# A change to a kernel

A Trainium2 kernel in raw Bass. Each change is traced through the code before it is run; then its result is given, and at the end why.

## The inputs

From the reference program:

~~~python
kernel_name = 'mk_adaln_d1_jaxref_r8_2cc42c'
~~~

The reference program's inputs, by name, type and shape:

~~~text
L0_attn_x: float32 [4, 512, 128]
L0_attn_Wq: float32 [128, 128]
L0_attn_bq: float32 [128]
L0_attn_Wk: float32 [128, 128]
L0_attn_bk: float32 [128]
L0_attn_Wv: float32 [128, 128]
L0_attn_bv: float32 [128]
L0_attn_Wo: float32 [128, 128]
L0_attn_bo: float32 [128]
L0_ffn_Wm: float32 [128, 128]
L0_ffn_bm: float32 [128]
L0_ffn_expert_emb: float32 [16, 16]
L0_ffn_W1: float32 [16, 16, 64]
L0_ffn_b1: float32 [16, 64]
L0_ffn_W2: float32 [16, 64, 16]
L0_ffn_b2: float32 [16, 16]
L0_ffn_Wo: float32 [128, 128]
L0_ffn_bo: float32 [128]
L0_c: float32 [4, 128]
L0_wmod: float32 [128, 768]
~~~

## The kernel

This version passes the check below. Parts that the changes do not touch are left out, as marked.

~~~python
from contextlib import ExitStack
import numpy as np
import concourse.bass as bass
from concourse import mybir
ALU = mybir.AluOpType
ACT = mybir.ActivationFunctionType
AX = mybir.AxisListType
BF16 = mybir.dt.bfloat16
F32 = mybir.dt.float32
P = 128
NB, T, D = 4, 512, 128
TT = T // P
NH, HS = 16, 8
NR = HS // 2
NP = NH // 2
BLK = 64
NS = T // BLK
NG = 2
GP = NP // NG
VW = P // GP
FH, FD, NE, FI = 8, 16, 16, 64
# ... lines 22 to 29 left out
PARTS_R = (0, 1, 2, 0, 1, 0)
# ... lines 31 to 43 left out
LN_LINKS, ROPE_LINKS, SHIFT_LINKS, NORM_LINKS, SPLIT_LINKS, ROUTE_LINKS = 7, 4, 4, 2, 3, (0, 5, 10, 14)
# ... lines 45 to 59 left out
STEPS = [(2 * q + hp, half) for q in range(FH // 4) for half in range(2) for hp in range(2)]
EH = NEP // 2
UNITS = NG * NU + len(STEPS) * EH
RING = 8
CONSUMED = NG * NSS + 2 * len(STEPS)
GMS = 2 * FH
HALVES = 2 * len(STEPS)
MAXIMA = [[("max", g, u) for u in range(len(MAX_UNITS))] for g in range(NG)]
MAXIMA = MAXIMA[0] + MAXIMA[1][:6] + [("mT", 0)] + MAXIMA[1][6:] + [("mT", 1)]
CHUNKS = {}
for t in range(2, HALVES + 1):
    CHUNKS[t] = MAXIMA[(len(MAXIMA) - 1) * (t - 2) // (HALVES - 1):(len(MAXIMA) - 1) * (t - 1) // (HALVES - 1)]
CHUNKS[HALVES + 1] = MAXIMA[-1:]
CB0_AT = HALVES - 2
CB0_LATE, CB1_EARLY = HALVES - 1, HALVES - 1
# ... lines 75 to 77 left out
UNITS0 = [[("max", g, u) for u in range(len(MAX_UNITS))] for g in range(NG)]
# ... lines 79 to 81 left out
def slots():
    order = [("early", k) for k in range(2)]
    late = []
    for g in range(NG):
        for i in range(NSS):
            order += [(part, g, u) for u in range(NU) if SCORE_UNITS[u][0] == i and (g or u >= EARLY) for part in ("half", "scores")]
# ... lines 88 to 91 left out
def columns_of(slot):
    if slot[0] == "early":
        return EARLY * T
    if slot[0] in ("half", "scores"):
# ... lines 96 to 107 left out
def opening():
    def ahead(uses):
        return [("second", use) for use in uses]
    parts = [PREPARE + ["v"] + ahead(PREPARE), ALONE]
    parts += [[use if phase == "first" else (phase, use) for uses in WOVEN.values() for phase, use in uses]]
    parts[2] += ahead(["v", ("oT", 0), ("oT", 1)])
    parts += [ahead(LEFT[:-2]), ahead(LEFT[-2:])]
# ... lines 115 to 128 left out
for t in range(2, HALVES + 2):
    MIDDLE += ["cb0"] * (t == CB0_AT) + CHUNKS[t]
MIDDLE += ["cb1", "fo"]
MISC = {("first", 0): OPENING, ("loop", 0): MIDDLE, ("loop", 1): MIDDLE,
# ... lines 133 to 137 left out
for phase, uses in MISC.items():
# ... lines 139 to 141 left out
SOFT, EXPERT = NG * NU, len(STEPS) * EH
CONSUMER = {"softmax": [u // NU * NSS + SCORE_UNITS[u % NU][0] for u in range(SOFT)],
            "experts": [2 * (u // EH) + 1 for u in range(EXPERT)]}
GROUPS = {"softmax": NG * NSS, "experts": 2 * len(STEPS)}
assert SOFT % 2 == 0 and EXPERT % 2 == 0
def softmax_at(m, turn=None):
    if turn is None and m == 0:
        return 0, 0, None
    b = m - 1 if turn is None else turn
    return UNITS * b + SOFT, CONSUMED * b + GROUPS["softmax"], "experts"
def experts_at(b, last=False):
    if last:
        return UNITS * b + SOFT, CONSUMED * b + GROUPS["softmax"], "experts"
    return UNITS * b + 2 * SOFT, CONSUMED * b + 2 * GROUPS["softmax"], "softmax"
# ... lines 156 to 159 left out
K_BLOCKS = [(c, a, j) for c, j in enumerate(PARTS_R) for a in range(2)]
STACKED = {"k_dense": 16 * NC, "q_block0": 16 * len(Q_BLOCKS[0]), "q_block1": 16 * len(Q_BLOCKS[1]), "q_dense": 16 * NC, "k_block": 32 * NC}
FROM_SCALAR = 3
ENDS = [("", slice(0, T // 2), slice(0, TT // 2)), ("+", slice(T // 2, T), slice(TT // 2, TT))]
CREDIT = {
    "misc_read": 2, "ring_read": 2, "nm_ready": NG,
    "k_dense_stacked": STACKED["k_dense"], "q_block0_stacked": 0, "q_block1_stacked": STACKED["q_block1"], "q_dense_stacked": STACKED["q_dense"],
    "k_block_stacked": 0, "shift_stacked0": 96,
    "shift_stacked1": 96, "t_stacked": 16 * NC, "gm_ready0": GMS // 2, "gm_ready1": GMS // 2, "biased": GMS // 2, "stored": 16,
}
def build(nc, x, pack_a, pack_b, pack_c, w1_rows, shift_ones, out):
    with ExitStack() as ctx:
        def sb(name, shape, dt=F32):
            return ctx.enter_context(nc.sbuf_tensor(name, shape, dt))
        big = ctx.enter_context(nc.psum_tensor("big", [P, 4, T], F32))
# ... lines 175 to 184 left out
        xs = sb("xs", [P, NB, TT, D])
# ... lines 186 to 188 left out
        minus_half = sb("minus_half", [P, TT])
# ... lines 190 to 201 left out
        stats = sb("stats", [P, 2, TT, 6])
        mean = sb("mean", [P, 2, TT])
        var = sb("var", [P, 2, TT])
        rpow = sb("rpow", [P, 2, TT])
        rtmp = sb("rtmp", [P, 2, TT])
        rstd = sb("rstd", [P, 2, TT])
        xn = sb("xn", [P, TT, D])
# ... lines 209 to 218 left out
        mx = sb("mx", [P, NG, GP, NS])
        nm = sb("nm", [GP * NS, NG, 3, P], BF16)
        nmr = sb("nmr", [GP * NS, P])
        ring = sb("ring", [P, RING, 2 * T])
        osb = sb("osb", [P, T])
        rden = sb("rden", [P, NG, TT * GP, 2])
        y = sb("y", [P, TT, NG, GP, 2, HS])
        yT = sb("yT", [P, T])
        xb = sb("xb", [P, TT, D])
        x1 = sb("x1", [P, TT, D])
        x1b = sb("x1b", [P, TT, D])
# ... lines 230 to 233 left out
        lg = sb("lg", [P, TT * FH, NE])
        ex = sb("ex", [P, TT * FH, NE])
        first = sb("first", [P, TT * FH, NE])
        second = sb("second", [P, TT * FH, NE])
        top = sb("top", [P, TT * FH])
        tot = sb("tot", [P, TT * FH])
        rtot = sb("rtot", [P, TT * FH])
# ... lines 241 to 249 left out
        osum_of = [t.rearrange("p (t h) e -> p t (h e)", t=TT) for t in lg_of]
# ... lines 251 to 261 left out
        w1p = gm[:, 6, :].bitcast(BF16)
        s = {n: ctx.enter_context(nc.semaphore(n)) for n in (
            "a_loaded", "b_loaded", "c_loaded", "x0_loaded", "x1_loaded", "x_loaded", "w1_loaded", "ones_loaded",
            "nought_ready", "zeroed", "cleared", "k_block_cleared", "spare_cleared", "mod_linked", "marks", "tabled", "shapes_ready", "exp_ready", "abs_ready", "sil_ready", "mod_ready",
            "gates_filled", "setup_link", "modb_ready", "w1_ready", "summed", "rows_cleared", "tokens_one",
            "var_ready", "pow_ready", "xn_ready", "out_gates", "w1_rounded", "w1_less", "expert_gates", "xb_ready", "x1b_ready",
            "misc_filled", "misc_read", "ring_filled", "ring_read", "consumed", "acc_read",
# ... lines 269 to 275 stand in the diff
            if here[0] in HOSTS:
                host = HOSTS[here[0]]
                return MISC_START[host] + MISC[host].index((here[0], name))
            return MISC_START[here] + MISC[here].index(name)
        def bank(here, name):
            n = use_of(here, name)
            if here[0] in ("first", "second"):
# ... lines 283 to 285 left out
        def wait_bank_free(eng, here, name):
            if here[0] in ("first", "second"):
                before = OPENING_PREVIOUS[use_of(here, name)]
                if before is not None:
                    eng.wait_ge(s["misc_read"], before + 1 + CREDIT["misc_read"])
# ... lines 291 to 294 left out
        def wait_read(eng, here, name):
            eng.wait_ge(s["misc_read"], use_of(here, name) + 1 + CREDIT["misc_read"])
        def wait_stacked(eng, stack, b):
            name = f"{stack}_stacked"
            if isinstance(b, int) and b * STACKED[stack] + CREDIT[name] == 0:
                return
            eng.wait_ge(s[name], b * STACKED[stack] + CREDIT[name])
# ... lines 302 to 308 left out
        def wait_softmax_over(eng, m, turn=None):
            if turn is not None:
                wait_consumed(eng, softmax_at(None, turn), GROUPS["softmax"] - 1)
            elif m:
                wait_consumed(eng, softmax_at(m - 1), GROUPS["softmax"] - 1)
# ... lines 314 to 322 left out
        def shift_rows(eng, b, g, halves=range(2)):
            eng.wait_ge(s["nm_ready"], b * NG + g + 1 + CREDIT["nm_ready"])
            for a in halves:
                for j in range(3):
                    r = 3 * a + j
                    eng.dma_start(q_dense_of[b][r:r + 1, GP * g:GP * g + GP, :],
                                  nm[:, g, j, BLK * a:BLK * a + BLK]).then_inc(shift_stacked[g], 16)
# ... lines 330 to 342 left out
        def _(sp):
            xv = x.rearrange("b (t p) d -> p b t d", p=P)
            sp.dma_start(xs[:, 0], xv[:, 0]).then_inc(s["x0_loaded"], 16)
            sp.dma_start(cc[:, :], pack_c).then_inc(s["c_loaded"], 16)
            sp.dma_start(ca[:, :], pack_a).then_inc(s["a_loaded"], 16)
            sp.dma_start(xs[:, 1], xv[:, 1]).then_inc(s["x1_loaded"], 16)
            sp.dma_start(w1f, w1_rows).then_inc(s["w1_loaded"], 16)
            sp.dma_start(cb[:, :], pack_b).then_inc(s["b_loaded"], 16)
            for b in range(2, NB):
                sp.dma_start(xs[:, b], xv[:, b]).then_inc(s["x_loaded"], 16)
            for n in ("k_dense_stacked", "q_block1_stacked", "q_dense_stacked", "shift_stacked0", "shift_stacked1", "t_stacked", "stored"):
                sp.sem_inc(s[n], CREDIT[n])
# ... lines 355 to 375 left out
            def stack_shift(b, groups=range(NG)):
# ... lines 377 to 385 left out
            def spread_weights(here, slots=range(GMS)):
                wait_read(sp, here, "wT")
                for n in slots:
                    h, half = weighted(n)
                    r = 32 * (h // 2) + 2 * (h % 2) + half
                    src = wT[r:r + 29:4, :].unsqueeze(1).to_broadcast([NE // 2, FD, T])
                    sp.dma_start(gm[:, n, :], src).then_inc(w_spread[n], 16)
            def store(here, unit="fo", tiles=slice(0, TT)):
# ... lines 394 to 413 left out
            for b in range(NB - 2):
                here = ("loop", b)
# ... lines 416 to 425 left out
            sp.wait_ge(s["tail_ones"], 1)
# ... lines 427 to 434 left out
            sp.wait_ge(s["stored"], 16 * (NB - 1 + len(ENDS)) + CREDIT["stored"])
        @block.gpsimd
        def _(pool):
# ... lines 438 to 446 left out
            def rsqrt(n, norm):
                pool.wait_ge(s["var_ready"], n + 1)
                pool.tensor_tensor(rpow[:, norm, :], var[:, norm, :], minus_half[:, :], ALU.pow).then_inc(s["pow_ready"], 1)
            rsqrt(0, 0)
# ... lines 451 to 463 left out
            def stack_q(b):
# ... lines 465 to 468 left out
                if b > 1:
                    pool.wait_ge(s["t_stacked"], 16 * NC * (b - 1) + CREDIT["t_stacked"])
# ... lines 471 to 478 left out
            def k_blocks(b, blocks):
                for c, a, j in blocks:
                    block_diagonal(pool, k_block_of[b], c, a, j, 64, "k_block")
            def cut_weights(k):
# ... lines 483 to 486 left out
                pool.tensor_tensor(rounded, w1p, less, ALU.mult).then_inc(s["w1_less"], 1)
# ... lines 488 to 492 left out
            def fold_out(b, here=None):
# ... lines 494 to 496 left out
                pool.tensor_tensor(wog[:, :], B["woT"], gate[:, 0, b, :], ALU.mult).then_inc(ready, 1)
                pool.tensor_tensor(bog[:, :], B["bout"], gate[:, 0, b, :], ALU.mult).then_inc(ready, 1)
                pool.wait_ge(ready, 2 * b + 2)
                pool.tensor_tensor(xb[:, :, :], xs[:, b, :, :],
                                   bog[:, :].unsqueeze(1).to_broadcast([P, TT, D]), ALU.add).then_inc(s["xb_ready"], 1)
            def fold_experts(here):
                b = here[1]
                pool.wait_ge(s["misc_read"], MISC_START[here] + CREDIT["misc_read"])
                ready = s["expert_gates"]
                pool.tensor_tensor(bofg[:, :], B["bof"], gate[:, 1, b, :], ALU.mult).then_inc(ready, 1)
                for k in range(2):
                    pool.tensor_tensor(wofg[:, k, :], wof[:, k, :], gate[:, 1, b, :], ALU.mult).then_inc(ready, 1)
            def add_bias(here):
# ... lines 510 to 512 left out
                pool.tensor_tensor(x1b[:, :, :], x1[:, :, :],
                                   bofg[:, :].unsqueeze(1).to_broadcast([P, TT, D]), ALU.add).then_inc(s["x1b_ready"], 1)
            def experts_out(b, blocks=(), between={}):
                blocks = list(blocks)
                for n in range(1, GMS, 2):
                    pool.wait_ge(w_spread[n], 16 * b + 32)
                    pool.wait_ge(s["gm_ready1"], b * (GMS // 2) + n // 2 + GMS // 2)
                    wait_taken(pool, b, n)
                    pool.tensor_tensor(gm[:, n, :], biased[n // 2 % 2], gm[:, n, :], ALU.mult).then_inc(s["gm_ready1"], 1)
                    k_blocks(b + 2, blocks[:2])
                    del blocks[:2]
                    if n in (7, 9):
# ... lines 525 to 530 stand in the diff
                    pool.tensor_tensor(gm[:, h, :], gm[:, h, :], gm[:, 4 + h, :], ALU.add).then_inc(s["summed"], 1)
                    pool.wait_ge(s["summed"], 4 * b + h + 1)
            pool.sem_inc(s["gm_ready1"], CREDIT["gm_ready1"])
            rsqrt(1, 0)
            stack_q(0)
            rsqrt(2, 0)
            pool.wait_ge(s["ones_loaded"], 16)
# ... lines 538 to 541 left out
            k_blocks(0, K_BLOCKS)
# ... lines 543 to 547 left out
            k_blocks(1, K_BLOCKS)
# ... lines 549 to 561 left out
            pool.wait_ge(s["tokens_one"], 1)
            for b in range(NB - 2):
                here = ("loop", b)
                fold_experts(here)
                rsqrt(2 * b + 3, 1)
                wait_read(pool, here, "lg")
# ... lines 568 to 577 stand in the diff
            wait_read(pool, here, "lg")
            fold_out(NB - 1, here)
            add_bias(here)
            experts_out(NB - 2, between={5: lambda: rsqrt(2 * NB - 1, 1)})
            fold_experts(("last", NB - 1))
            add_bias(("tail", NB - 1))
# ... lines 584 to 586 left out
        def _(act):
            act.sem_inc(s["ring_read"], CREDIT["ring_read"])
            act.sem_inc(s["biased"], CREDIT["biased"])
# ... lines 590 to 594 left out
            act.activation(sil[:, 0, :], C["cT"], ACT.Exp, scale=-1.0).then_inc(s["exp_ready"], 1)
# ... lines 596 to 613 left out
            def transform(kind, phase, u, src, dst, func, scale):
                act.wait_ge(s["ring_filled"], phase[0] + u + 1)
                wait_slot_free(act, kind, phase, u)
                act.activation(dst, src, func, scale=scale).then_inc(s["ring_read"], 1)
            def turn(b, parts=range(3)):
                if 0 in parts:
                    for stack in ("q_block0", "q_block1", "k_block"):
# ... lines 621 to 625 left out
            def softmax(phase, between):
                for u in range(SOFT):
                    if u in between:
                        between[u]()
                    src = big[:, 2 * (u % 2):2 * (u % 2) + 2, :]
                    dst = ring[:, (phase[0] + u) % RING, :].rearrange("p (k w) -> p k w", k=2)
                    transform("softmax", phase, u, src, dst, ACT.Exp, SCALE)
            def take_sums(phase, groups=range(NG)):
# ... lines 634 to 636 left out
            def route(here):
                wait_read(act, here, "lg")
                act.activation(ex[:, :, :], lg_of[here[1]], ACT.Exp).then_inc(s["ex_ready"], 1)
            def load_table(func):
                act.activation(tabled[:, 0:1], minus_half[:, 0:1], func).then_inc(s["tabled"], 1)
            def add_bias(b, phase, n):
                _, half = weighted(n)
                wait_consumed(act, phase, n)
# ... lines 645 to 651 stand in the diff
                    src = big[:, 2 * (u % 2):2 * (u % 2) + 2, :]
                    dst = ring[:, (phase[0] + u) % RING, :].rearrange("p (k w) -> p k w", k=2)
                    if b == NB - 1 and u == EXPERT - 1:
                        for k in range(2):
                            transform("experts", phase, u, src[:, k], dst[:, k], ACT.Gelu, 1.0)
                    else:
                        transform("experts", phase, u, src, dst, ACT.Gelu, 1.0)
# ... lines 659 to 664 stand in the diff
                act.wait_ge(s["tabled"], k)
                load_table(func)
            def tail_route():
                change_table(2 * NB - 2, ACT.Exp)
                route(("tail", NB - 1))
                change_table(2 * NB - 1, ACT.Gelu)
            act.wait_ge(s["shapes_ready"], 1)
            load_table(ACT.Exp)
# ... lines 673 to 681 left out
            turn(1)
            softmax(softmax_at(0), {})
            take_sums(softmax_at(0))
            for b in range(NB - 2):
                softmax(softmax_at(None, b), {
                    TURN_AT[0]: lambda: turn(b + 2, [0]), TURN_AT[1]: lambda: turn(b + 2, [1]),
# ... lines 688 to 695 stand in the diff
            experts(NB - 2, experts_at(NB - 2), {2: lambda: take_sums(softmax_at(NB - 1), [1]), TAIL_ROUTE_AT: tail_route})
            experts(NB - 1, experts_at(NB - 1, last=True))
        @block.vector
        def _(dve):
            for n in ("misc_read", "nm_ready", "gm_ready0"):
                dve.sem_inc(s[n], CREDIT[n])
# ... lines 702 to 709 left out
            def route_links(b, part):
                done = [ROUTE_LINKS[part]]
                def link(ins):
                    done[0] += 1
                    assert done[0] <= ROUTE_LINKS[part + 1]
                    ins.then_inc(s["route_link"], 1)
                    dve.wait_ge(s["route_link"], b * ROUTE_LINKS[-1] + done[0])
# ... lines 717 to 723 left out
            def silu():
# ... lines 725 to 727 left out
                dve.tensor_tensor(sil[:, 2, :], sil[:, 0, :], C["cT"], ALU.mult).then_inc(s["sil_ready"], 1)
# ... lines 729 to 734 left out
            def fold_gates(k):
                dve.wait_ge(s["abs_ready"], 2 * k + 2)
                link(dve.tensor_scalar(graw[k], graw[k], 0.0, 2.0, ALU.is_ge, ALU.mult))
                link(dve.tensor_scalar(gabs[k], gabs[k], 0.25, None, ALU.max))
                link(dve.scalar_tensor_tensor(out=gate[:, k, :, :], in0=graw[k], scalar=-1.0, in1=gabs[k],
                                              op0=ALU.add, op1=ALU.mult))
            def pick_modulation(b, norm):
                dve.tensor_copy(modb[:, norm, :], mod[:, :, b]).then_inc(s["modb_ready"], 1)
            def statistics(src, b, n, norm, link):
                if b or norm:
                    pick_modulation(b, norm)
# ... lines 746 to 751 stand in the diff
                link(dve.scalar_tensor_tensor(out=var[:, norm, :], in0=dev_e, scalar=EPS * D, in1=dev_o,
                                              op0=ALU.add, op1=ALU.add))
                dve.tensor_scalar(mean[:, norm, :], mean[:, norm, :], 0.5, None, ALU.mult)
                link(dve.scalar_tensor_tensor(out=rtmp[:, norm, :], in0=rtmp[:, norm, :], scalar=0.25, in1=rtmp[:, norm, :],
                                              op0=ALU.mult, op1=ALU.mult))
# ... lines 757 to 762 stand in the diff
                link(dve.scalar_tensor_tensor(out=rtmp[:, norm, :], in0=rtmp[:, norm, :], scalar=-0.5, in1=var[:, norm, :],
# ... lines 764 to 773 stand in the diff
                wait_filled(dve, here, unit)
                dve.tensor_scalar(dst[:, :], bank(here, unit), scale, shift, ALU.mult, ALU.add).then_inc(s["misc_read"], 1)
            def cut(src, parts, link, done, halves=(0, 1)):
                if 0 in halves:
                    link(dve.tensor_copy(parts[0][:, :], src))
                    link(dve.tensor_tensor(rest[:, :], src, parts[0][:, :], ALU.subtract))
                if 1 in halves:
                    link(dve.tensor_copy(parts[1][:, :], rest[:, :]))
                    dve.tensor_tensor(parts[2][:, :], rest[:, :], parts[1][:, :], ALU.subtract).then_inc(s[done], 1)
            def rotate(here, b):
                link = links("rope_link", ROPE_LINKS, b)
                wait_filled(dve, here, "ue")
                dve.scalar_tensor_tensor(out=rot[:, :], in0=bank(here, "ue"), scalar=A["be"], in1=A["cos"],
                                         op0=ALU.add, op1=ALU.mult).then_inc(s["misc_read"], 1)
                wait_filled(dve, here, "uo")
                dve.scalar_tensor_tensor(out=rest[:, :], in0=bank(here, "uo"), scalar=A["bd"], in1=A["sin"],
                                         op0=ALU.add, op1=ALU.mult).then_inc(s["misc_read"], 1)
                wait_read(dve, here, "uo")
                link(dve.tensor_tensor(rot[:, :], rot[:, :], rest[:, :], ALU.subtract))
            def cut_rotated(b, half=None):
                if half != 1:
                    for stack in ("k_dense", "q_dense"):
# ... lines 796 to 800 left out
            def values(here, b, turn=None):
                wait_softmax_over(dve, b, turn)
                wait_filled(dve, here, "v")
                src = bank(here, "v").rearrange("q (s p d) -> q s p d", s=NS, p=NP)
                bv = A["bv"].rearrange("q (p a d) -> q p a d", p=NP, a=2)
                for a in range(2):
                    h = slice(BLK * a, BLK * a + BLK)
                    dst = vals[h, :, :, (HS + 1) * a:(HS + 1) * a + HS]
                    ins = dve.tensor_tensor(dst.rearrange("q p s d -> q s p d"), src[h],
                                            bv[h, :, a, :].unsqueeze(1).to_broadcast([BLK, NS, NP, HS]), ALU.add)
                ins.then_inc(s["misc_read"], 1)
            def maximum(here, g, u):
# ... lines 813 to 816 left out
                src = bank(here, unit)[:, 0:n * w].rearrange("p (n w) -> p n w", w=w)
                dve.tensor_reduce(mx[:, g, k:k + n, blk], src, AX.X, ALU.max).then_inc(s["misc_read"], 1)
            def maxima(here, b, uses):
                for use in uses:
                    if use[0] == "max":
                        maximum(here, *use[1:])
                    else:
                        shift(here, b, use[1])
            def shift(here, b, g):
                link = links("shift_link", SHIFT_LINKS, b, g, NG)
# ... lines 827 to 837 stand in the diff
                link = links("norm_link", NORM_LINKS, m, g, NG)
                unit = ("oT", g)
                wait_filled(dve, here, unit)
                rows = bank(here, unit).rearrange("p (k c) -> p k c", c=VW)[:, :, 0:2 * (HS + 1)]
                rows = rows.rearrange("p k (a d) -> p k a d", a=2)
                link(dve.reciprocal(rden[:, g], rows[:, :, :, HS]))
                dve.tensor_tensor(y[:, :, g], rows[:, :, :, 0:HS].rearrange("p (t k) a d -> p t k a d", k=GP),
                                  rden[:, g].rearrange("p (t k) a -> p t k a", k=GP).unsqueeze(4)
                                  .to_broadcast([P, TT, GP, 2, HS]),
                                  ALU.mult).then_inc(s["misc_read"], 1)
            def take_sum(m):
                wait_consumed(dve, softmax_at(m), NG * NSS - 1)
# ... lines 850 to 861 left out
            def tokens(here):
# ... lines 863 to 867 left out
                dve.wait_ge(s["t_stacked"], 16 * NC * b + CREDIT["t_stacked"])
                cut(tf[:, :], tp, link, "tp_ready")
            def route(here, parts=(0, 1, 2)):
                b, n = here[1], TT * FH
# ... lines 872 to 875 left out
                src = bank(here, "lg").rearrange("p (n e) -> p n e", e=NE)
                if 0 in parts:
                    link = route_links(b, 0)
                    wait_filled(dve, here, "lg")
                    link(dve.tensor_reduce(top[:, :], src, AX.X, ALU.max))
                    if here[0] != "tail":
                        dve.wait_ge(s["stored"], 16 * b + CREDIT["stored"])
                    dve.tensor_tensor(lg, src, wide(top), ALU.subtract).then_inc(s["misc_read"], 1)
                    wait_read(dve, here, "lg")
                    link(dve.scalar_tensor_tensor(out=first[:, :, :], in0=lg, scalar=0.0, in1=order,
                                                  op0=ALU.is_equal, op1=ALU.mult))
                    link(dve.tensor_reduce(top[:, :], first[:, :, :], AX.X, ALU.max))
                    link(dve.tensor_tensor(first[:, :, :], first[:, :, :], wide(top), ALU.is_equal))
                    link(dve.scalar_tensor_tensor(out=second[:, :, :], in0=first[:, :, :], scalar=TAKEN,
                                                  in1=lg, op0=ALU.mult, op1=ALU.add))
                if 1 in parts:
# ... lines 892 to 894 left out
                    link(dve.tensor_tensor(second[:, :, :], second[:, :, :], order, ALU.mult))
                    link(dve.tensor_reduce(top[:, :], second[:, :, :], AX.X, ALU.max))
                    link(dve.tensor_tensor(second[:, :, :], second[:, :, :], wide(top), ALU.is_equal))
                if 2 in parts:
# ... lines 899 to 903 left out
                    link(dve.tensor_tensor(first[:, :, :], first[:, :, :], ex[:, :, :], ALU.mult))
                    scattered = second[:, :, :].rearrange("p (q g) c -> p q (g c)", g=2)
                    scattered = scattered.rearrange("p q (e r f) -> p q r f e", r=2, f=2)
                    for r in range(2):
                        ins = dve.tensor_tensor(scattered[:, :, r], first[:, r::2, :].rearrange("p q (f e) -> p q f e", f=2),
                                          rtot[:, r::2].unsqueeze(2).unsqueeze(3).to_broadcast([P, n // 2, 2, NE // 2]), ALU.mult)
# ... lines 910 to 919 left out
            def product(n, half, cols):
                return dve.scalar_tensor_tensor(out=gm[:, n, cols], in0=acc[:, n % 2, cols], scalar=B["b2"][:, half:half + 1],
                                                in1=gm[:, n, cols], op0=ALU.add, op1=ALU.mult)
# ... lines 923 to 927 left out
            def experts_out(here, phase, ahead=False, between={}, cb0_at=CB0_AT):
                b = here[1]
                for n in range(GMS):
                    if n % 2 == 0 or b >= SHARED:
                        _, half = weighted(n)
                        wait_consumed(dve, phase, n)
                        dve.wait_ge(w_spread[n], 16 * b + 32)
                        if here[0] == "last" and n == GMS - 1:
                            for _, cols, _ in ENDS:
                                product(n, half, cols).then_inc(s["gm_ready1"], 1)
                        else:
                            product(n, half, slice(0, T)).then_inc(s[f"gm_ready{n % 2}"], 1)
                    if n + 2 == cb0_at:
                        comb(here, 0)
                    if ahead:
                        maxima(here, b + 2, CHUNKS[n + 2])
                    if n in between:
                        between[n]()
                if here[0] == "last":
                    dve.wait_ge(s["x1b_ready"], b + 1)
                    for part, cols, _ in ENDS:
                        comb(here, 1, part, cols)
                    for part, cols, _ in ENDS:
                        sum_up(here, part, cols)
                    return
                if GMS in between:
                    between[GMS]()
# ... lines 955 to 960 stand in the diff
            dve.wait_ge(s["x0_loaded"], 16)
            norm_link = links("ln_link", 2 * NB * LN_LINKS, 0)
            statistics(xs[:, 0], 0, 0, 0, norm_link)
            silu()
            normalise(xs[:, 0], 0, 0, norm_link)
            modulation()
            pick_modulation(0, 0)
# ... lines 968 to 971 left out
            statistics(xs[:, 1], 1, 1, 0, norm_link)
            rotate(here, 0)
            cut_rotated(0)
            normalise(xs[:, 1], 1, 0, norm_link)
            ones_for_sums()
            values(here, 0)
            modulate(0, hT, ahead, "xT", 1)
            wait_read(dve, ahead, "xT")
            dve.wait_ge(s["x_loaded"], 16 * (NB - 2))
            statistics(xs[:, 2], 2, 2, 0, norm_link)
            rotate(ahead, 1)
# ... lines 983 to 985 left out
            for k, uses in enumerate(WOVEN.values()):
                for phase, use in uses:
                    if phase == "first":
                        maxima(here, 0, [use])
                    else:
                        maxima(ahead, 1, [use])
                if k in FOLD_AT:
                    fold_gates(FOLD_AT.index(k))
                if k == FOLD_AT[-1]:
                    dve.sem_inc(s["gates_filled"], 1)
            values(ahead, 1)
            divide(ahead, 0, 0)
            divide(ahead, 0, 1)
            normalise(xs[:, 2], 2, 0, norm_link)
            maxima(ahead, 1, LEFT)
            for b in range(NB - 2):
                here = ("loop", b)
# ... lines 1003 to 1005 left out
                statistics(x1, b, 2 * b + 3, 1, norm_link)
                rotate(here, b + 2)
                normalise(x1, 2 * b + 3, 1, norm_link)
                cut_rotated(b + 2, 0)
                modulate(1, hT2, here, "x1T", 2 * b + 3)
                cut_rotated(b + 2, 1)
                tokens(here)
                route(here)
# ... lines 1014 to 1026 stand in the diff
            statistics(x1, NB - 2, 2 * NB - 2, 1, norm_link)
            normalise(x1, 2 * NB - 2, 1, norm_link)
            modulate(1, hT2, here, "x1T", 2 * NB - 2)
            tokens(here)
            route(here)
            divide(here, NB - 1, 0)
            divide(here, NB - 1, 1)
            take_weights(here)
            dve.memset(dense0[96:P].rearrange("r h t -> r (h t)").bitcast(F32), BF16_ONES).then_inc(s["tail_ones"], 1)
            tail = ("tail", NB - 1)
            def tail_residual():
                residual(tail)
                statistics(x1, NB - 1, 2 * NB - 1, 1, norm_link)
# ... lines 1040 to 1042 left out
            experts_out(here, experts_at(NB - 2), between={
                0: lambda: turn_output(tail), 2: tail_residual, 5: lambda: normalise(x1, 2 * NB - 1, 1, norm_link),
                7: tail_tokens, 9: lambda: route(tail, [0]), 11: lambda: route(tail, [1]),
                13: lambda: route(tail, [2]), GMS: lambda: take_weights(tail)}, cb0_at=CB0_LATE)
            experts_out(("last", NB - 1), experts_at(NB - 1, last=True))
        @block.tensor
        def _(pe):
# ... lines 1050 to 1065 left out
            def transposed(here, unit, tiles):
                wait_bank_free(pe, here, unit)
                for t, src in enumerate(tiles):
                    ins = pe.transpose(bank(here, unit)[0:P, P * t:P * t + P], src, ident[:, :])
                filled(ins)
            def norm1(here, n):
                pe.wait_ge(s["xn_ready"], n + 1)
                transposed(here, "xT", [xn[:, t, :] for t in range(TT)])
# ... lines 1074 to 1110 left out
            def scores(m, phase, u, halfway=None):
                g = u // NU
                pe.wait_ge(s["ring_read"], phase[0] + u + 1)
                for bank, items in enumerate(SCORE_UNITS[u % NU][1]):
                    dst = big[:, 2 * (u % 2) + bank, :]
                    for j, (k, blk, at) in enumerate(items):
                        p, w = GP * g + k, T - BLK * blk
                        matmul(dst[:, at:at + w], blocks(k_block_of[m], p, blk), q_dense_of[m][:, p, BLK * blk:T], start=(j == 0), stop=False)
                    n, apart = len(items), items[-1][2] or BLK
                    diagonals = dst[:, 0:n * apart].rearrange("p (n w) -> p n w", w=apart)[:, :, 0:BLK]
                    ins = matmul(diagonals, identb[:, :],
                                 earlier_query[:, :].unsqueeze(1).to_broadcast([P, n, BLK]), start=False)
                    if halfway and not bank:
                        halfway()
                ins.then_inc(s["ring_filled"], 1)
            def weigh(m, phase, g, i):
                last = max(u for u in range(NU) if SCORE_UNITS[u][0] == i)
                pe.wait_ge(s["ring_read"], phase[0] + g * NU + last + 1 + CREDIT["ring_read"])
                if g == 0 and i == 0 and m < len(LAST_IN_ACC):
                    pe.wait_ge(s["misc_read"], LAST_IN_ACC[m] + 1 + CREDIT["misc_read"])
                if i == 0 and phase[2]:
                    pe.wait_ge(s["acc_read"], NG * m)
                    wait_taken(pe, m - 1, g - 2)
                for blk in SOFT_STEPS[i]:
                    for k in range(GP):
                        u, at = HOME[k, blk]
                        ins = matmul(acc[VW * k:VW * k + VW, g, BLK * blk:T], vals[:, GP * g + k, blk, :],
                                     ring[:, (phase[0] + g * NU + u) % RING, at:at + T - BLK * blk],
                                     start=(i == 0), stop=(i == NSS - 1))
                ins.then_inc(s["consumed"], 1)
# ... lines 1141 to 1151 stand in the diff
                late = []
                for g in range(NG):
                    if g:
                        pe.wait_ge(shift_stacked[g], 96 * (m + 1) + CREDIT["shift_stacked0"])
                    for i in range(NSS):
                        for u in range(NU):
                            if SCORE_UNITS[u][0] == i and (g or u >= EARLY):
                                scores(m, phase, g * NU + u, between.get(("half", g, u)))
                                if ("scores", g, u) in between:
                                    between["scores", g, u]()
                        late.append((g, i))
                        if len(late) > 2:
                            was = late.pop(0)
                            weigh(m, phase, *was)
                            if ("weigh", *was) in between:
                                between["weigh", *was]()
                        if (g, i) in between:
                            between[g, i]()
                for was in late:
                    weigh(m, phase, *was)
            def turn_output(here):
                transposed(here, "yT", [y[:, t].rearrange("p g k a d -> p (g k a d)") for t in range(TT)])
            def project_out(here):
# ... lines 1175 to 1177 left out
                for t in range(TT):
                    ins = matmul(bank(here, "ao")[:, D * t:D * t + D], yT_of[here[1]][:, P * t:P * t + P], wog[:, :])
                filled(ins)
            def turn_residual(here, n):
                pe.wait_ge(s["xn_ready"], n + 1)
                transposed(here, "x1T", [xn[:, t, :] for t in range(TT)])
# ... lines 1184 to 1187 left out
            def logits(here):
                wait_bank_free(pe, here, "lg")
                wait_read(pe, here, "tT")
                for t in range(TT):
                    ins = matmul(bank(here, "lg")[:, P * t:P * t + P], tf[:, P * t:P * t + P], B["emb"])
                filled(ins)
            def routed(here):
                pe.wait_ge(s["w_ready"], here[1] + 1)
                transposed(here, "wT", [second[:, FH * t:FH * t + FH, :].rearrange("p h e -> p (h e)") for t in range(TT)])
# ... lines 1197 to 1204 left out
            def outputs(b, phase, sums_read, step, k):
# ... lines 1206 to 1209 left out
                pe.wait_ge(s["ring_read"], phase[0] + u0 + EH + CREDIT["ring_read"] + (1 if halved else 0))
# ... lines 1211 to 1237 left out
            def fold(here, part="", tiles=range(TT)):
# ... lines 1239 to 1245 left out
            def wait_tokens(b):
                pe.wait_ge(s["w1_ready"], 1)
                pe.wait_ge(s["tokens_one"], 1)
                pe.wait_ge(s["t_stacked"], 16 * NC * (b + 1) + CREDIT["t_stacked"])
            def experts(here, phase, sums_read, ahead=False, next_sums=None, begun=0, between={}, before_fo=(), cb0_at=CB0_AT):
# ... lines 1251 to 1253 left out
                for t in range(begun, HALVES + 2):
                    step, k = t // 2, t % 2
                    units = CHUNKS[t - 1] if t >= 3 and ahead else []
                    if step < len(STEPS):
                        hidden(b, phase, step, 2 * k)
                    maxima(here, units[:1])
                    if step < len(STEPS):
                        hidden(b, phase, step, 2 * k + 1)
# ... lines 1262 to 1267 stand in the diff
                        values(here)
                    elif t == 1:
                        sums_out(here, next_sums, 1)
                    if t == 2 and begun:
                        outputs(b, phase, sums_read, 0, 0)
                    elif t == 2:
                        if ahead:
# ... lines 1275 to 1282 left out
                    if t in between:
                        between[t]()
                    if t == cb0_at:
                        combine(here, 0, 0)
                    if t == CB1_EARLY and not ahead:
# ... lines 1288 to 1290 left out
                if here[0] == "last":
                    for part, cols, _ in ENDS:
                        combine(here, 1, 1, part, cols)
                    for part, _, tiles in ENDS:
                        fold(here, part, range(tiles.start, tiles.stop))
                    return
# ... lines 1297 to 1304 stand in the diff
                    early_scores(b + 2, softmax_at(None, b + 1), 1)
                if before_fo:
                    before_fo[1]()
                fold(here)
            here = ("first", 0)
            norm1(here, 0)
            pe.wait_ge(s["a_loaded"], 16)
# ... lines 1312 to 1315 left out
            ahead = ("second", 0)
            norm1(ahead, 1)
            project(ahead)
# ... lines 1319 to 1323 left out
            def woven(slot):
                def step():
# ... lines 1326 to 1329 left out
                    maxima(ahead, [use for phase, use in WOVEN[slot] if phase == "second"])
                return step
            for k in range(2):
                early_scores(0, softmax_at(0), k)
                woven(("early", k))()
            softmax(0, softmax_at(0), {slot: woven(slot) for slot in WOVEN})
            values(ahead)
            pe.wait_ge(s["ones_loaded"], 32)
            early_scores(1, softmax_at(1), 0)
            for g in range(NG):
                sums_out(ahead, 0, g)
            maxima(ahead, LEFT[:4])
            early_scores(1, softmax_at(1), 1)
            maxima(ahead, LEFT[4:])
            for b in range(NB - 2):
                here = ("loop", b)
# ... lines 1346 to 1349 left out
                softmax(b + 1, softmax_at(None, b), {
                    ("scores", 0, EARLY): first_links, ("scores", 0, EARLY + 1): lambda: project(here),
                    ("scores", 0, 8): lambda: turn_residual(here, 2 * b + 3),
                    ("scores", 1, 0): lambda: tokens(here), (1, 0): lambda: logits(here),
                    (1, 3): lambda: sums_out(here, b + 1, 0)})
                experts(here, experts_at(b), NG * b + 2 * NG, ahead=True, next_sums=b + 1)
            here = ("late", NB - 2)
            turn_output(here)
            softmax(NB - 1, softmax_at(NB - 1), {
                ("scores", 0, EARLY): lambda: project_out(here), ("scores", 1, 0): lambda: turn_residual(here, 2 * NB - 2),
                (1, 0): lambda: tokens(here), ("scores", 1, 3): lambda: logits(here),
                (1, 3): lambda: sums_out(here, NB - 1, 0)})
            tail, last = ("tail", NB - 1), experts_at(NB - 1, last=True)
# ... lines 1363 to 1373 left out
            experts(here, experts_at(NB - 2), NG * NB, next_sums=NB - 1, between={
# ... lines 1375 to 1377 left out
            experts(("last", NB - 1), last, NG * NB, begun=2)
# ... lines 1379 to 1445 left out
~~~

## The check

Each version is built for the chip and then run in the instruction-level simulator with its race detector on. The run must end, and the outputs must be finite and agree with the reference within bounds. A version can fail by a data race, a semaphore race, a deadlock, NaN or inf, wrong values, a read of memory that it has not written, or a refusal by the build. The simulator fills memory that was never written with NaN and refuses most reads of bytes that still belong to an earlier tile.

## Change 1, to the kernel above

~~~diff
--- before.py
+++ after.py
@@ -269,7 +269,7 @@
             "qk_ready", "qk_turned", "k_dense_stacked", "q_block0_stacked", "q_block1_stacked", "q_dense_stacked", "k_block_stacked", "nm_ready",
             "shift_stacked0", "shift_stacked1", "tp_ready", "t_stacked", "ex_ready", "w_ready",
             "gm_ready0", "gm_ready1", "biased", "stored", "ln_link", "rope_link", "shift_link", "norm_link", "split_link",
-            "route_link", "tail_ones")}
+            "route_link", "tail_ones", "nmr_ready", "nm_rounded")}
         w_spread = [ctx.enter_context(nc.semaphore(f"w_spread{k}")) for k in range(GMS)]
         shift_stacked = [s["shift_stacked0"], s["shift_stacked1"]]
         def use_of(here, name):
@@ -525,6 +525,11 @@
                         sum_halves(b, range(n - 7, n - 5))
                     if n in between:
                         between[n]()
+            def shift_rest(b):
+                pool.wait_ge(s["nmr_ready"], b - 1)
+                pool.tensor_copy(nm[:, 0, 1, :], nmr[:, :]).then_inc(s["nm_rounded"], 1)
+                pool.wait_ge(s["nm_rounded"], b - 1)
+                pool.tensor_tensor(nm[:, 0, 2, :], nmr[:, :], nm[:, 0, 1, :], ALU.subtract).then_inc(s["nm_ready"], 1)
             def sum_halves(b, heads):
                 for h in heads:
                     wait_weighted(pool, b, 4 + h)
@@ -568,10 +573,8 @@
                 fold_out(b + 1, here)
                 add_bias(here)
                 stack_q(b + 2)
-                if b + 3 < NB:
-                    rsqrt(2 * b + 4, 0)
                 stack_k(b + 2, b)
-                experts_out(b, K_BLOCKS)
+                experts_out(b, K_BLOCKS, {9: lambda: shift_rest(b + 2), 11: lambda: rsqrt(2 * b + 4, 0) if b + 3 < NB else None})
             here = ("late", NB - 2)
             fold_experts(here)
             rsqrt(2 * NB - 2, 1)
@@ -645,7 +648,7 @@
                 wait_weighted(act, b, n - 4)
                 act.activation(biased[n // 2 % 2], acc[:, 1, :], ACT.Identity,
                                bias=B["b2"][:, half:half + 1]).then_inc(s["biased"], 1)
-            def experts(b, phase, between={}):
+            def experts(b, phase, between={}, ending=None):
                 for u in range(EXPERT):
                     if u in between:
                         between[u]()
@@ -659,6 +662,8 @@
                     n = u // 2 - 2
                     if b < SHARED and u % 2 and n > 0 and n % 2:
                         add_bias(b, phase, n)
+                if ending:
+                    ending()
                 if b < SHARED:
                     add_bias(b, phase, GMS - 1)
             def change_table(k, func):
@@ -688,8 +693,7 @@
                     TURN_AT[2]: lambda: turn(b + 2, [2]), SUM_AT: lambda: take_sums(softmax_at(None, b), [0]),
                     ROUTE_AT: lambda: route(("loop", b))})
                 change_table(2 * b + 1, ACT.Gelu)
-                experts(b, experts_at(b))
-                change_table(2 * b + 2, ACT.Exp)
+                experts(b, experts_at(b), ending=lambda: change_table(2 * b + 2, ACT.Exp))
             softmax(softmax_at(NB - 1), {SUM_AT: lambda: take_sums(softmax_at(NB - 1), [0]),
                                          ROUTE_AT: lambda: route(("late", NB - 2))})
             change_table(2 * NB - 3, ACT.Gelu)
@@ -746,6 +750,8 @@
                 for t in range(TT):
                     ins = dve.bn_stats(stats[:, norm, t, :], src[:, t, :])
                 link(ins)
+                variance(norm, link)
+            def variance(norm, link):
                 _, mean_e, dev_e, _, mean_o, dev_o = (stats[:, norm, :, k] for k in range(6))
                 link(dve.tensor_tensor(rtmp[:, norm, :], mean_e, mean_o, ALU.subtract))
                 dve.tensor_tensor(mean[:, norm, :], mean_e, mean_o, ALU.add)
@@ -757,6 +763,14 @@
                 dve.scalar_tensor_tensor(out=var[:, norm, :], in0=var[:, norm, :], scalar=1.0 / D, in1=rtmp[:, norm, :],
                                          op0=ALU.mult, op1=ALU.add).then_inc(s["var_ready"], 1)
             def normalise(src, n, norm, link):
+                root(n, norm, link)
+                for t in range(TT):
+                    ins = normal(src, norm, t)
+                ins.then_inc(s["xn_ready"], 1)
+            def normal(src, norm, t):
+                return dve.tensor_scalar(xn[:, t, :], src[:, t, :], mean[:, norm, t:t + 1], rstd[:, norm, t:t + 1],
+                                         ALU.subtract, ALU.mult)
+            def root(n, norm, link):
                 dve.wait_ge(s["var_ready"], n + 1)
                 dve.wait_ge(s["pow_ready"], n + 1)
                 link(dve.tensor_tensor(rtmp[:, norm, :], rpow[:, norm, :], rpow[:, norm, :], ALU.mult))
@@ -764,10 +778,6 @@
                                               op0=ALU.mult, op1=ALU.mult))
                 link(dve.scalar_tensor_tensor(out=rstd[:, norm, :], in0=rtmp[:, norm, :], scalar=1.5, in1=rpow[:, norm, :],
                                               op0=ALU.add, op1=ALU.mult))
-                for t in range(TT):
-                    ins = dve.tensor_scalar(xn[:, t, :], src[:, t, :], mean[:, norm, t:t + 1], rstd[:, norm, t:t + 1],
-                                            ALU.subtract, ALU.mult)
-                ins.then_inc(s["xn_ready"], 1)
             def modulate(norm, dst, here, unit, n):
                 scale, shift = modb[:, norm, 3 * norm + 1:3 * norm + 2], modb[:, norm, 3 * norm:3 * norm + 1]
                 dve.wait_ge(s["modb_ready"], n + 1)
@@ -827,11 +837,16 @@
                 unit = ("mT", g)
                 wait_filled(dve, here, unit)
                 dve.wait_ge(shift_stacked[g], 96 * b + CREDIT["shift_stacked0"])
+                if here[0] == "loop" and g:
+                    dve.wait_ge(s["nm_ready"], b * NG + g + CREDIT["nm_ready"])
                 src = bank(here, unit)[0:GP * NS, 0:P]
                 link(dve.tensor_scalar(nm[:, g, 0, :], src, -1.0, None, ALU.mult))
                 dve.scalar_tensor_tensor(out=nmr[:, :], in0=src, scalar=-1.0, in1=nm[:, g, 0, :],
                                          op0=ALU.mult, op1=ALU.subtract).then_inc(s["misc_read"], 1)
                 wait_read(dve, here, unit)
+                if here[0] == "loop" and g == 0:
+                    dve.sem_inc(s["nmr_ready"], 1)
+                    return
                 link(dve.tensor_copy(nm[:, g, 1, :], nmr[:, :]))
                 dve.tensor_tensor(nm[:, g, 2, :], nmr[:, :], nm[:, g, 1, :], ALU.subtract).then_inc(s["nm_ready"], 1)
             def divide(here, m, g):
@@ -955,6 +970,21 @@
                 comb(here, 1)
                 dve.wait_ge(s["x1b_ready"], b + 1)
                 sum_up(here)
+            def norm_parts(b):
+                src, n = xs[:, b], 2 * b - 2
+                def first_tiles():
+                    pick_modulation(b, 0)
+                    for t in range(2):
+                        dve.bn_stats(stats[:, 0, t, :], src[:, t, :])
+                def last_tiles():
+                    dve.bn_stats(stats[:, 0, 2, :], src[:, 2, :])
+                    norm_link(dve.bn_stats(stats[:, 0, 3, :], src[:, 3, :]))
+                def begin():
+                    root(n, 0, norm_link)
+                    normal(src, 0, 0)
+                return {3: first_tiles, 5: last_tiles, 7: lambda: variance(0, norm_link), 12: begin,
+                        13: lambda: normal(src, 0, 1), 14: lambda: normal(src, 0, 2),
+                        15: lambda: normal(src, 0, 3).then_inc(s["xn_ready"], 1)}
             for k in range(GMS):
                 dve.sem_inc(w_spread[k], 16)
             here, ahead = ("first", 0), ("second", 0)
@@ -1014,13 +1044,9 @@
                 divide(here, b + 1, 0)
                 take_sum(b + 1)
                 take_weights(here)
-                if b + 3 < NB:
-                    statistics(xs[:, b + 3], b + 3, 2 * b + 4, 0, norm_link)
                 values(here, b + 2, b)
                 divide(here, b + 1, 1)
-                if b + 3 < NB:
-                    normalise(xs[:, b + 3], 2 * b + 4, 0, norm_link)
-                experts_out(here, experts_at(b), ahead=True)
+                experts_out(here, experts_at(b), ahead=True, between=norm_parts(b + 3) if b + 3 < NB else {})
             here = ("late", NB - 2)
             turn_output(here)
             residual(here)
@@ -1141,11 +1167,13 @@
             def sums_out(here, m, g):
                 pe.wait_ge(s["acc_read"], NG * m + g + 1)
                 transposed(here, ("oT", g), [sums[g][:, P * t:P * t + P] for t in range(TT)])
+            def wait_scores(m):
+                wait_stacked(pe, "q_dense", m + 1)
+                wait_stacked(pe, "k_block", m + 1)
+                pe.wait_ge(shift_stacked[0], 96 * (m + 1) + CREDIT["shift_stacked0"])
             def early_scores(m, phase, k):
                 if k == 0:
-                    wait_stacked(pe, "q_dense", m + 1)
-                    wait_stacked(pe, "k_block", m + 1)
-                    pe.wait_ge(shift_stacked[0], 96 * (m + 1) + CREDIT["shift_stacked0"])
+                    wait_scores(m)
                 for u in range(EARLY // 2 * k, EARLY // 2 * (k + 1)):
                     scores(m, phase, u)
             def softmax(m, phase, between):
@@ -1262,6 +1290,9 @@
                     maxima(here, units[1:2])
                     if t >= 3:
                         outputs(b, phase, sums_read, step - 1, k)
+                    if t == HALVES and ahead:
+                        wait_scores(b + 2)
+                        scores(b + 2, softmax_at(None, b + 1), 0)
                     maxima(here, units[2:])
                     if t == 1 and ahead:
                         routed(here)
@@ -1297,8 +1328,8 @@
                 if before_fo:
                     before_fo[0]()
                 if ahead:
+                    scores(b + 2, softmax_at(None, b + 1), 1)
                     maxima(here, CHUNKS[HALVES + 1])
-                    early_scores(b + 2, softmax_at(None, b + 1), 0)
                     combine(here, 1, 0)
                 combine(here, 1, 1)
                 if ahead:
~~~

### Trace

1. The hunks in order.
 - Semaphores `nmr_ready` and `nm_rounded` are added.
 - Pool gains `shift_rest(b)`: it reads `nmr`, writes `nm[:,0,1]` and `nm[:,0,2]`, and increments `nm_ready`.
 - The Pool loop moves `rsqrt(2*b+4, 0)` into `experts_out` at n=11 and calls `shift_rest(b+2)` at n=9.
 - ScalarE's `experts` gains `ending`, so the Exp table change comes before the last `add_bias`.
 - `statistics` is split off into `variance`; `normalise` is split into `root` and `normal`.
 - `shift` on VectorE: for a loop turn with g=0 it stops after the `nmr` write and increments `nmr_ready`; for g=1 it first waits on `nm_ready`.
 - `norm_parts` spreads the norm of batch b+3 over VectorE's `experts_out`.
 - TensorE: `wait_scores` is split out, and early score units 0 and 1 move, unit 0 to t==HALVES.

2. New names and operands. `nmr` is F32 in SBUF and `nm` is BF16 in SBUF. Pool's `tensor_copy` and `tensor_tensor` touch SBUF only, which GpSimd may do; neither operand is PSUM. Both semaphores are in the dictionary that creates them.

3. `nm_ready` with two incrementers. The credit is 2, and batches 0 and 1 add 4, giving 6. For b=2, g=0, Pool's final subtract makes it 7. VectorE for g=1 waits `b * NG + g + CREDIT["nm_ready"]` = 4+1+2 = 7 before it overwrites `nmr`. It then makes 8. The DMA side waits 4+0+1+2 = 7 and 8. For b=3 the values are 9 and 10. Within a batch the two engines' increments are ordered by that wait, and it also covers VectorE's reuse of `nmr` after Pool's reads.

4. `nmr_ready` values. VectorE does `sem_inc` once for b=2 and once for b=3. Pool waits `b - 1` = 1, then 2. Is the `nmr` write complete at that `sem_inc`, which the sequencer executes alone? `wait_read(dve, here, unit)` stands before it, and the `nmr` instruction itself carries the `misc_read` increment, so the data has landed. Inside Pool the copy increments `nm_rounded` and is waited on before the subtract reads `nm[:, 0, 1, :]`. The old DMA reads of `nm[:,0]` finished before VectorE passed the `shift_stacked[g]` wait, and Pool follows it.

5. The links of `shift`. Before the change each call made two links: `link(dve.tensor_scalar(nm[:, g, 0, :], ...))` and `link(dve.tensor_copy(nm[:, g, 1, :], nmr[:, :]))`. The call is `links("shift_link", SHIFT_LINKS, b, g, NG)` with SHIFT_LINKS = 4. Two links times NG=2 is 4, so the constant is a batch's total over both groups. `divide` agrees: one link per call, NORM_LINKS = 2, same g and NG arguments. The body of `links` is left out. The printed sibling `route_links` starts `done` at the part's offset, increments the semaphore by one per link and waits for `b * ROUTE_LINKS[-1] + done[0]`. The LN constant fits a running closure too: 4 links in statistics and 3 in normalise make 7. The arguments b, g and NG thus fix a base of 4*b + 2*g for `shift_link`.

6. Does the early return leave the count short? After batches 0 and 1, neither called with here[0] == "loop", the count is 8.
 - b=2, g=0: base 8. The `tensor_scalar` link raises the count to 9 and waits for 9, which is met. Then `return`; the second link is never issued. The count stays 9.
 - b=2, g=1: base 8+2 = 10. The first link raises the count to 10 and waits for 11. No other printed instruction increments `shift_link`, and the only later increments are on VectorE's own queue behind this wait.

 VectorE therefore stops there for ever. No hunk adds a make-up increment or changes SHIFT_LINKS. The old code satisfied the same wait: g=0 reached 10, then g=1's first link reached 11.

7. What hangs behind it. `("mT", 1)` is the sole entry of `CHUNKS[HALVES + 1]`, so VectorE stops at n=15 of loop turn b=0. `nm_ready` stays at 7 and the DMA for g=1, waiting for 8, is not issued. TensorE needs `shift_stacked[1]` in the next softmax. The outputs are never finished.

8. A second possible cycle. Pool does `shift_rest` at n=9 before `rsqrt` at n=11, and VectorE's `begin` at n=12 waits `pow_ready`. So VectorE must reach `("mT", 0)` by CHUNKS[14], because `maxima` at n runs before `between[n]`. The position depends on `len(MAX_UNITS)`, which is left out, so this stays undecided.

9. ScalarE's table change. The Exp table now loads before the `ACT.Identity` of the last `add_bias`. The Trainium skill's ScalarE activation page says the cheap functions, identity among them, are in every set. Closed for values.

10. Split norm. `bn_stats` for t=0..2 are not linked; the one for t=3 is, on the same queue. VectorE is strict FIFO by that skill's PSUM page, so the linked completion covers the earlier three. `variance` makes 3 links at n=7, `root` makes 3 at n=12; together with one for `bn_stats` the total stays 7. The `var_ready` value 2*b+5 is what `rsqrt` at n=11 waits for.

11. TensorE. `scores` unit 0 at t==16 comes after `hidden` has ended (step 8 is not below 8), so `ring_filled` order holds: all expert units, then softmax units. `wait_scores` requires `shift_stacked[0]` only, which depends on `nm_ready` 7. That is reached, unless step 8 bites.

12. Weighing. The memory orderings of the new Pool work are closed by the waits of steps 3 and 4. The link count is not: on every schedule the g=1 shift of batch 2 waits for 11 with 10 reached. The one reservation is the unprinted body of `links`, whose arguments and constants fit this count. The forecast is a hang of VectorE in the first loop turn.

Verdict before the run: it deadlocks (chance of passing: 14 in 100).

### Result

The version deadlocked.

~~~text
DeadlockException: Deadlock detected!
simulate(): machine quiescent with 14 timeline(s) still parked — deadlock:
  Core 0: DVE waits for an instruction of its own.
  Core 0: DVE is stuck at I-2219 (TensorScalarPtr, kernel.py:844): shift_link (Sem163) is 10 and must be >= 11. DVE I-2221 (TensorCopy, kernel.py:850) would add 1, but comes 1 instruction after this wait, on the same engine; 3 more instructions would add to it.
  Core 0: PL is stuck at I-579 (TensorTensor, kernel.py:506): misc_read (Sem138) is 162 and must be >= 165. DVE I-2219 (TensorScalarPtr, kernel.py:8
~~~

## Trying a fix

Step 6 found it: VectorE stands in batch 2's second shift with `shift_link` at 10 of 11, because the early `return` leaves one link out. The repair must supply that increment; made before the `return`, it keeps `SHIFT_LINKS` right for the other batches.

~~~diff
--- before.py
+++ after.py
@@ -846,4 +846,5 @@
                 wait_read(dve, here, unit)
                 if here[0] == "loop" and g == 0:
+                    dve.sem_inc(s["shift_link"], 1)
                     dve.sem_inc(s["nmr_ready"], 1)
                     return
~~~

The g=0 shift of batch 2 now ends at 10, g=1 reaches 11 and 12, and batch 3 starts from 12. The increment follows the wait for 9 on the same queue, so it races with no wait. VectorE got as far as the g=1 shift, so step 8's cycle did not close in the first turn. The remaining risk is a fault in the moved score units or the second turn that the hang hid. Chance of passing: 80 in 100.

The patched version passed the check.

The run bears out the forecast: the count closes and the second turn shows no fault behind it; the patched version was not run on a chip. The patch cures the fault, since every call again makes its two increments, and gives up no part of the change. Pool could instead have made the missing increment before its `nm_ready` one; that was not run. No hunk was tested alone.

## Why change 1 failed

A fixed base counts on every increment of the calls before it, whichever instruction makes it. The rule comes from the code: the call's arguments and the message both fit a base of 4*b + 2*g, though the body of `links` is left out. In the original kernel the second g=0 link supplied the missing count. A chip would hang as well, since the wait has no other source; not run.

The trace in hindsight. Step 6 decided it, resting on step 5's inference about the unprinted body of `links`, and the result confirms both. Step 11's "only" is too narrow, since `wait_scores` also waits for `q_dense` and `k_block`; the forecast did not rest on it. Recounts of steps 3, 7 and 10 hold: `nm_ready` 7 and 8, then 9 and 10; `("mT", 1)` at n=15; seven LN links.

Step 8's doubt, which rested on the left-out `MAX_UNITS`, is settled. VectorE was past n=12 when it stopped at `("mT", 1)`, so `begin` had got its `pow_ready`. The patched version keeps the same order and has no such cycle.

To carry over. When an early return or a move to another engine drops a linked instruction from a helper whose semaphore targets have a fixed base per call, recount the increments of every call against the next call's base.
